# A change to a kernel

A Trainium2 kernel in Tile for eight cores. Each change is traced through the code before it is run; then its result is given, and at the end why.

## The inputs

From the reference program:

~~~python
kernel_name = 'mk_sandwich_d1_jaxref_r8_d1a82f'
~~~

The reference program's inputs, by name, type and shape, before any split over the cores:

~~~text
L0_attn_x: bfloat16 [8, 512, 128]
L0_attn_Wq: bfloat16 [128, 128]
L0_attn_Wk1: bfloat16 [128, 128]
L0_attn_Wk2: bfloat16 [128, 128]
L0_attn_Wv: bfloat16 [128, 128]
L0_attn_Wo: bfloat16 [128, 128]
L0_attn_lambda_logit: bfloat16 [16]
L0_ffn_gate_w: bfloat16 [8, 128]
L0_ffn_w1: bfloat16 [8, 128, 352]
L0_ffn_w2: bfloat16 [8, 352, 128]
L0_ffn_w3: bfloat16 [8, 128, 352]
L0_ffn_sw1: bfloat16 [128, 192]
L0_ffn_sw2: bfloat16 [192, 128]
L0_ffn_sw3: bfloat16 [128, 192]
~~~

## The kernel

This version passes the check below. Lines that stand in the diff are not repeated here, as marked.

~~~python
import ml_dtypes
import numpy as np
import concourse.bass as bass
from concourse import mybir
from concourse.libnrt import PhysicalAddress, get_dma_mask_from_physical, logical_to_physical_core_id
BF = mybir.dt.bfloat16
F32 = mybir.dt.float32
I32 = mybir.dt.int32
ACT = mybir.ActivationFunctionType
ALU = mybir.AluOpType
B, T, D, H, HD = 8, 512, 128, 16, 8
NT = T // 128
NE, EH, SH = 8, 352, 192
SCALE = HD ** -0.5
EPS = 1e-5
ZLOW, ZHIGH = 1e-13, 1e13
def input_shard_spec():
    return {"L0_attn_x": (("core_a", "core_b", "hbm"), None, None)}
def _constants():
    ident = np.eye(128, dtype=np.float32)
    sel = np.zeros((128, 4, 128), np.float32)
    for i in range(4):
        for g in range(4):
            for d in range(HD):
                sel[(4 * i + g) * HD + d, g, 32 * i + d] = 1
    bias = np.zeros((128, 2), np.float32)
    bias[np.arange(4) * 32 + 8, 0] = 1
    bias[np.arange(4) * 32 + 9, 1] = 1
    return np.concatenate([ident, sel.reshape(128, 512), bias], 1).astype(ml_dtypes.bfloat16)
def kernel(tc, ins, outs):
    nc = tc.nc
    out = outs[0]
    x = ins["L0_attn_x"]
    w = {k: ins["L0_attn_" + k] for k in ("Wq", "Wk1", "Wk2", "Wv", "Wo")}
    lamx = ins["L0_attn_lambda_logit"]
    f = {k: ins["L0_ffn_" + k] for k in ("gate_w", "w1", "w2", "w3", "sw1", "sw2", "sw3")}
    cdram = nc.inline_tensor(_constants(), name="own_consts")
    with (
        tc.sbuf_pool(name="c", bufs=1) as C,
        tc.sbuf_pool(name="s", bufs=3) as SM,
        tc.sbuf_pool(name="d", bufs=2) as W2,
        tc.sbuf_pool(name="m", bufs=4) as W3,
        tc.psum_pool(name="big", bufs=2) as PB,
        tc.psum_pool(name="misc", bufs=2) as PM,
        tc.psum_pool(name="one", bufs=2) as PO,
    ):
        xs = C.tile([128, NT, D], BF, name="xs")
        cst = C.tile([128, 642], BF, name="cst")
        wn = {k: C.tile([128, 128], BF, name="wn_" + k) for k in w}
        lam = C.tile([128, H], BF, name="lam_in")
        gwn = C.tile([NE, 128], BF, name="gwn")
        xr = x[0].rearrange("(t p) d -> p t d", p=128)
        nc.sync.dma_start(out=xs[:], in_=xr)
        nc.scalar.dma_start(out=cst[:], in_=cdram[:, :])
        nc.sync.dma_start(out=wn["Wq"][:], in_=w["Wq"][:, :])
        nc.gpsimd.dma_start(out=wn["Wk1"][:], in_=w["Wk1"][:, :])
        nc.sync.dma_start(out=wn["Wk2"][:], in_=w["Wk2"][:, :])
        nc.scalar.dma_start(out=wn["Wv"][:], in_=w["Wv"][:, :])
        nc.sync.dma_start(out=lam[:], in_=lamx[:].partition_broadcast(128))
        nc.sync.dma_start(out=wn["Wo"][:], in_=w["Wo"][:, :])
        last_small = nc.sync.dma_start(out=gwn[:], in_=f["gate_w"][:, :])
        w1 = C.tile([128, NE, EH], BF, name="w1")
        w3 = C.tile([128, NE, EH], BF, name="w3")
        w2 = C.tile([128, NE, 3, 128], BF, name="w2")
        sw1 = C.tile([128, 256], BF, name="sw1")
        sw3 = C.tile([128, 256], BF, name="sw3")
        sw2 = C.tile([128, 2, 128], BF, name="sw2")
        def load_experts():
            nc.gpsimd.memset(sw1[:, SH:], 0.0)
            nc.gpsimd.memset(sw3[:, SH:], 0.0)
            nc.gpsimd.memset(sw2[64:128, 1, :], 0.0)
            nc.sync.dma_start(out=w1[:], in_=f["w1"].rearrange("e d f -> d e f"))
            nc.sync.dma_start(out=w3[:], in_=f["w3"].rearrange("e d f -> d e f"))
            nc.sync.dma_start(out=sw1[:, :SH], in_=f["sw1"][:, :])
            nc.sync.dma_start(out=sw3[:, :SH], in_=f["sw3"][:, :])
            for c in range(2):
                nc.sync.dma_start(out=w2[:, :, c, :],
                                  in_=f["w2"][:, c * 128:(c + 1) * 128, :].rearrange("e p d -> p e d"))
            nc.sync.dma_start(out=w2[0:96, :, 2, :], in_=f["w2"][:, 256:352, :].rearrange("e p d -> p e d"))
            nc.sync.dma_start(out=sw2[:, 0, :], in_=f["sw2"][0:128, :])
            nc.sync.dma_start(out=sw2[0:64, 1, :], in_=f["sw2"][128:192, :])
            nc.sync.dma_start(out=every[:, :, :], in_=x[:, :, :].to_broadcast([B - 1, T, D]))
        ident = cst[:, 0:128]
        sel = cst[:, 128:640]
        nhalf = C.tile([128, NT], F32, name="nhalf")
        nc.gpsimd.memset(nhalf[:], -0.5)
        ones = C.tile([128, 1], BF, name="ones")
        nc.gpsimd.memset(ones[:], 1.0)
# ... lines 89 to 95 stand in the diff
        nc.scalar.activation(warm[:], warm[:], ACT.Exp)
        def rstd(var, n, tag):
            v = SM.tile([128, n], F32, name="v_" + tag)
            nc.vector.tensor_scalar(v[:], var, EPS, None, ALU.add)
            r = SM.tile([128, n], F32, name="r_" + tag)
            nc.gpsimd.tensor_tensor(r[:], v[:], nhalf[:, 0:n], ALU.pow)
            return r
        def stats(src, tag):
            st = SM.tile([128, 6], F32, name="st_" + tag)
            nc.vector.bn_stats(st[:], src)
            mv = SM.tile([128, 2], F32, name="mv_" + tag)
            nc.vector.bn_aggr(mv[:], st[:])
            return mv, rstd(mv[:, 1:2], 1, tag)
        wt = {}
        for n, k in enumerate(("Wq", "Wk1", "Wk2")):
            ps = PB.tile([128, 512], F32, name="big")
            nc.tensor.matmul(ps[:], lhsT=wn[k][:], rhs=sel, start=True, stop=True)
            wt[k] = C.tile([128, 4, 128], BF, name="wt_" + k)
            nc.scalar.copy(wt[k][:].rearrange("p g c -> p (g c)"), ps[:])
        mv1 = C.tile([128, NT, 2], F32, name="mv1")
        for t in range(NT):
            st = SM.tile([128, 6], F32, name="st1")
            nc.vector.bn_stats(st[:], xs[:, t, :])
            nc.vector.bn_aggr(mv1[:, t, :], st[:])
        r1 = rstd(mv1[:, :, 1], NT, "x")
        xn = C.tile([128, NT, D], BF, name="xn")
        xT_ps = PM.tile([128, NT, 128], BF, name="misc")
        for t in range(NT):
            nc.vector.tensor_scalar(xn[:, t, :], xs[:, t, :], mv1[:, t, 0:1], r1[:, t:t + 1], ALU.subtract, ALU.mult)
            nc.tensor.transpose(xT_ps[:, t, :], xn[:, t, :], ident)
        xT = C.tile([128, T], BF, name="xT")
        for n in range(2):
            (nc.vector.tensor_copy, nc.scalar.copy)[n](
                xT[:, n * 256:(n + 1) * 256], xT_ps[:, 2 * n:2 * n + 2].rearrange("p t q -> p (t q)"))
        kb = C.tile([128, 2], F32, name="kbias")
# ... lines 131 to 137 stand in the diff
            for _ in range(count):
                k, g = order.pop(0)
                pool = next(banks)
                ps = pool.tile([128, 512], F32, name="misc" if pool is PM else "OM")
                nc.tensor.matmul(ps[:], lhsT=wt[("Wq", "Wk1", "Wk2")[k]][:, g, :], rhs=xT[:], start=True, stop=True)
                if k == 0:
                    nc.vector.tensor_copy(QT[:, g, :], ps[:])
                elif k == 1 and g < 2:
                    nc.scalar.activation(KT[0][:, g, :], ps[:], ACT.Identity, bias=kb[:, 0:1])
                else:
                    nc.vector.tensor_scalar(KT[k - 1][:, g, :], ps[:], kb[:, k - 1:k], None, ALU.add)
# ... lines 149 to 161 stand in the diff
            nc.vector.tensor_scalar(lamb[:], lamt[:], 0.5, 0.5, ALU.mult, ALU.add)
            ps = PM.tile([128, 128], BF, name="misc")
            nc.tensor.transpose(ps[:], wn["Wo"][:], ident)
            st = SM.tile([128, 6], F32, name="st_w")
# ... lines 166 to 179 stand in the diff
        OM = {}
        rbs = {}
        xfT = {}
        combs = {}
        def scores(j, i0, g0, t):
            nk, ng = j + 1, NG[j + 1]
            S = PB.tile([128, 2, 512], F32, name="big")
            for s in range(ng):
                for k in range(nk):
                    for b in range(2):
                        i, g = i0 + b, g0 + s
                        nc.tensor.matmul(
                            S[:, b, (s * nk + k) * 128:(s * nk + k + 1) * 128],
                            lhsT=KT[t][32 * i:32 * i + 32, g, k * 128:(k + 1) * 128],
                            rhs=QT[32 * i:32 * i + 32, g, j * 128:(j + 1) * 128],
                            start=True, stop=True)
            last_exp[0] = nc.scalar.activation(
                E[j][t][:, i0:i0 + 2, g0:g0 + ng, :],
                S[:, :, 0:ng * nk * 128].rearrange("p b (s k) -> p b s k", s=ng),
                ACT.Exp, scale=SCALE)
            dg = E[j][t][:, i0:i0 + 2, g0:g0 + ng, j * 128:nk * 128]
            nc.gpsimd.affine_select(
                out=dg, in_=dg, pattern=[[0, 2], [0, ng], [1, 128]], compare_op=ALU.is_ge,
                fill=0.0, base=0, channel_multiplier=-1)
        def values_of(j, i0, g0, t):
            nk, ng = j + 1, NG[j + 1]
            if g0 == 0 and t == 0:
                OM[j, i0] = PO.tile([128, 2, 8, HD + 1], F32, name="OM")
            O = OM[j, i0]
            for b in range(2):
                for s in range(ng):
                    i, g = i0 + b, g0 + s
                    h = 4 * i + g
                    for k in range(nk):
                        nc.tensor.matmul(
                            O[:, t, h - 4 * i0, :], lhsT=E[j][t][:, i, g, k * 128:(k + 1) * 128],
                            rhs=V[:, k, h, :], start=k == 0, stop=k == j)
        Osb = C.tile([128, NT, 2, H, HD + 1], F32, name="Osb")
        MSb = C.tile([128, NT, H], F32, name="MSb")
        MS = {}
        def drain(j, i0):
            nc.scalar.copy(Osb[:, j, :, 4 * i0:4 * i0 + 8, :], OM[j, i0][:])
        def drain_sums(j, i0):
            nc.scalar.copy(MSb[:, j, 4 * i0:4 * i0 + 8], MS[j, i0][:])
        def ratio(j, i0):
            O = Osb[:, j]
            if i0 == 0:
                rbs[j] = C.tile([128, H], BF, name=f"rb{j}")
            hs = slice(4 * i0, 4 * i0 + 8)
            rz = SM.tile([128, 8], F32, name="rz")
            nc.vector.reciprocal(rz[:], O[:, 1, hs, HD])
            rl = SM.tile([128, 8], F32, name="rl")
            nc.vector.tensor_tensor(rl[:], O[:, 0, hs, HD], rz[:], ALU.mult)
            nc.vector.tensor_tensor(rbs[j][:, hs], rl[:], lamb[:, hs], ALU.mult)
        def spread(j, i0):
            rb = rbs[j]
            Rs = W2.tile([128, 8, 128], BF, name="Rs")
            out = []
            for b in range(2):
                R = PM.tile([128, 4, 128], F32, name="misc")
                for g in range(4):
# ... lines 241 to 251 stand in the diff
            nk = j + 1
            Ms[j, i] = W3.tile([128, 4, nk, 128], BF, name="M")
            e2 = E[j][1][:, i].rearrange("p g (k q) -> p g k q", k=nk)
            nc.vector.tensor_tensor(Ms[j, i][:], e2, R.unsqueeze(2).to_broadcast([128, 4, nk, 128]), ALU.mult)
        def maxima(j, i):
            M = Ms[j, i]
            nc.vector.tensor_tensor(M[:], M[:], E[j][0][:, i].rearrange("p g (k q) -> p g k q", k=j + 1), ALU.max)
        def sums(j, i):
            M = Ms[j, i]
            i0 = i & 2
            if i == i0:
                MS[j, i0] = PM.tile([128, 8], F32, name="misc")
            for g in range(4):
                h = 4 * (i - i0) + g
                for k in range(j + 1):
                    nc.tensor.matmul(MS[j, i0][:, h:h + 1], lhsT=M[:, g, k], rhs=ones[:],
                                     start=k == 0, stop=k == j)
        n2s, dds, yTs, xfTs, combs, xes, Ys = {}, {}, {}, {}, {}, {}, {}
# ... lines 270 to 277 stand in the diff
            nc.vector.tensor_tensor(n2s[p][:, pairs[p].index(j)], O[:, 0, :, 0:HD], n1[:, :, 0:HD], ALU.subtract)
            bb = SM.tile([128, H], F32, name="bb")
            nc.vector.tensor_tensor(bb[:], O[:, 0, :, HD], n1[:, :, HD], ALU.add)
            cc = SM.tile([128, H], F32, name="cc")
            nc.vector.scalar_tensor_tensor(cc[:], MSb[:, j], 2.0, bb[:], ALU.mult, ALU.subtract)
# ... lines 283 to 427 stand in the diff
                nc.vector.tensor_tensor(mine[:, j, :], yn[:], x1[:, j, :], ALU.add)
        flag = C.tile([1, 1], I32, name="flag")
        def judge():
            z = Osb[:, :, :, :, HD]
            hi = SM.tile([128, 1], F32, name="hi")
            nc.vector.tensor_reduce(hi[:], z, mybir.AxisListType.XYZ, ALU.max)
            lo = SM.tile([128, 1], F32, name="lo")
            nc.vector.tensor_reduce(lo[:], z, mybir.AxisListType.XYZ, ALU.min)
            low = SM.tile([128, 1], F32, name="low")
            nc.vector.tensor_scalar(low[:], lo[:], ZLOW, None, ALU.is_lt)
            bad = SM.tile([128, 1], BF, name="bad")
            nc.vector.scalar_tensor_tensor(bad[:], hi[:], ZHIGH, low[:], ALU.is_gt, ALU.add)
            ps = PM.tile([128, 1], F32, name="misc")
            nc.tensor.matmul(ps[0:1, :], lhsT=bad[:], rhs=ones[:], start=True, stop=True)
            nc.vector.tensor_copy(flag[:], ps[0:1, :])
        def row_maxima(j):
            nk = j + 1
            stage = C.tile([128, 4, 128], BF, name="stage")
            nc.vector.memset(stage[:], 0.0)
            for i in range(4):
                for g in range(4):
                    for t in range(2):
                        ps = PM.tile([128, 512], F32, name="misc")
                        nc.tensor.matmul(ps[:, 0:nk * 128], lhsT=QT[32 * i:32 * i + 32, g, j * 128:(j + 1) * 128],
                                         rhs=KT[t][32 * i:32 * i + 32, g, 0:nk * 128], start=True, stop=True)
                        sr = SM.tile([128, 512], F32, name="sr")
                        nc.vector.tensor_copy(sr[:, 0:nk * 128], ps[:, 0:nk * 128])
                        dg = sr[:, j * 128:nk * 128]
                        nc.gpsimd.affine_select(out=dg, in_=dg, pattern=[[-1, 128]], compare_op=ALU.is_ge,
                                                fill=-3e38, base=0, channel_multiplier=1)
                        m = SM.tile([128, 1], F32, name="rowmax")
                        nc.vector.tensor_reduce(m[:], sr[:, 0:nk * 128], mybir.AxisListType.X, ALU.max)
                        r = 32 * i + 8 + t
                        nc.vector.tensor_scalar(stage[:, g, r:r + 1], m[:], -1.0, None, ALU.mult)
            ps = PM.tile([128, 4, 128], F32, name="misc")
            for g in range(4):
# ... lines 464 to 469 stand in the diff
            OM.clear()
            for j in reversed(range(NT)):
                row_maxima(j)
                for i0 in (0, 2):
                    for g0 in range(0, 4, NG[j + 1]):
                        for t in range(2):
                            scores(j, i0, g0, t)
                            values_of(j, i0, g0, t)
                    drain(j, i0)
                    ratio(j, i0)
                    for b, r in enumerate(spread(j, i0)):
                        scale(j, i0 + b, r)
                        maxima(j, i0 + b)
                        sums(j, i0 + b)
                    drain_sums(j, i0)
# ... lines 485 to 496 stand in the diff
                finish(p)
        units = [(j, i0, g0, t) for j, i0 in ((3, 0), (3, 2), (0, 0), (0, 2), (2, 0), (2, 2), (1, 0), (1, 2))
                 for g0 in range(0, 4, NG[j + 1]) for t in range(2)]
        NU = len(units)
        LAG = 3
        due = {}
        def at(n, fn, *args):
            due.setdefault(n, []).append((fn, args))
        Rs = {}
        def spread_to(j, i0):
            for b, r in enumerate(spread(j, i0)):
                Rs[j, i0 + b] = r
        def scale_by(j, i):
            scale(j, i, Rs[j, i])
# ... lines 511 to 518 stand in the diff
            (1, 2): (44, 45, 45, (46, 46), (46, 46), (47, 47), 48),
        }
        for (j, i0), v in halves.items():
            at(v[0], drain, j, i0)
            at(v[1], ratio, j, i0)
        for (j, i0), (_, _, b_, c, d, e, s) in halves.items():
            at(b_, spread_to, j, i0)
            for b in range(2):
                at(c[b], scale_by, j, i0 + b)
                at(d[b], maxima, j, i0 + b)
                at(e[b], sums, j, i0 + b)
            at(s, drain_sums, j, i0)
        av = {}
        for u in range(NU):
            s = u + LAG if u < 40 else (43, 43, 44, 44)[u - 40]
            av.setdefault(s, []).append(u)
# ... lines 535 to 558 stand in the diff
            project(4)
            n = 0
            while n < NU or due:
                if n < NU:
                    scores(*units[n])
                if n == 1:
                    values()
                if n == 0:
                    load_experts()
                project(start.get(n, 0))
                if n == 5:
                    small_weights()
                for u in av.get(n, ()):
                    values_of(*units[u])
                for fn, args in due.pop(n, []):
                    fn(*args)
                n += 1
        unsafe = nc.values_load(flag[0:1, 0:1], engines=[mybir.EngineType.PE, mybir.EngineType.DVE,
                                                         mybir.EngineType.Activation, mybir.EngineType.Pool],
                                min_val=0, max_val=256,
                                skip_runtime_bounds_check_because="a count of at most 2 for each of 128 partitions")
        with tc.If(unsafe > 0, preferred_fallthrough_block=False):
            redo()
        with tc.collective(replica_groups=[list(range(8))], shared_outs=[every[:]], sems=1) as cc:
            (recv,) = cc.sems
            for arm in tc.SwitchCoreId([mybir.EngineType.Pool], n=128):
                rank = arm.logical % 8
                phys = [logical_to_physical_core_id(arm.logical - rank + r, arm.node_id_4) for r in range(8)]
                masks = [get_dma_mask_from_physical(p, phys[0]) for p in phys]
                if rank == 0:
                    cc.wait_entry_barrier(synchronizes=[every[:]])
                    cc.wait_inc(recv, sum(bin(m).count("1") for m in masks[1:]), acquire=[every[:]])
                else:
                    pa = PhysicalAddress.from_phys(phys[0], node_id=arm.node_id_4)
                    cc.remote_dma(
                        every[rank - 1].rearrange("(t p) d -> p t d", p=128), mine[:],
                        remote_sem=recv, pid=pa.pnc, routing_id=pa.rid, dma_engine_mask=masks[rank])
        nc.sync.dma_start(out=out[0].rearrange("(t p) d -> p t d", p=128), in_=mine[:])
        nc.sync.dma_start(out=out[1:8], in_=every[:, :, :])
~~~

## The check

Each version is built for the chip and then run in the instruction-level simulator with its race detector on. The run must end, and the outputs must be finite and agree with the reference within bounds. A version can fail by a data race, a semaphore race, a deadlock, NaN or inf, wrong values, a read of memory that it has not written, or a refusal by the build. The simulator fills memory that was never written with NaN and refuses most reads of bytes that still belong to an earlier tile. Tile gives a tile its slot at its first write; tiles of one tag take their slots in the order in which the code first writes them, while other ready work may be reordered; a deadlock over slots is found when the kernel is built.

## Change 1, to the kernel above

~~~diff
--- before.py
+++ after.py
@@ -89,7 +89,7 @@
         V = C.tile([128, NT, H, HD + 1], BF, name="V")
         nc.gpsimd.memset(V[:, :, :, HD:HD + 1], 1.0)
         every = nc.dram_tensor("every_rows", [B - 1, T, D], BF)
-        zrow = C.tile([1, 256], BF, name="zrow")
+        zrow = C.tile([1, 384], BF, name="zrow")
         nc.gpsimd.memset(zrow[:], 0.0)
         warm = C.tile([128, 1], F32, name="warm")
         nc.gpsimd.memset(warm[:], 0.0)
@@ -131,7 +131,7 @@
         nc.vector.tensor_copy(kb[:], cst[:, 640:642])
         QT = C.tile([128, 4, T], BF, name="QT")
         KT = [C.tile([128, 4, T], BF, name=f"KT{t}") for t in range(2)]
-        wvo = C.tile([128, 2, 128], BF, name="wvo")
+        wv = C.tile([128, 128], BF, name="wv")
         order = [(k, g) for g in range(4) for k in range(3)]
         banks = iter([PM, PM, PO, PO, PM, PM, PO, PM, PM, PO, PM, PM])
         def project(count):
@@ -149,13 +149,15 @@
         def values():
             ps = PM.tile([128, 128], BF, name="misc")
             nc.tensor.transpose(ps[:], wn["Wv"][:], ident)
-            nc.vector.tensor_copy(wvo[:, 0, :], ps[:])
+            nc.vector.tensor_copy(wv[:], ps[:])
             ps = PM.tile([128, NT, 128], F32, name="misc")
             for t in range(NT):
-                nc.tensor.matmul(ps[:, t], lhsT=xT[:, t * 128:(t + 1) * 128], rhs=wvo[:, 0, :], start=True, stop=True)
+                nc.tensor.matmul(ps[:, t], lhsT=xT[:, t * 128:(t + 1) * 128], rhs=wv[:], start=True, stop=True)
             nc.vector.tensor_copy(V[:, :, :, 0:HD], ps[:].rearrange("p t (h d) -> p t h d", d=HD))
         lamb = C.tile([128, H], F32, name="lamb")
         gwT = C.tile([128, NE], BF, name="gwT")
+        wo = C.tile([128, 128 + NE], BF, name="wo")
+        xg = C.tile([128, NT, NE], F32, name="xg")
         def small_weights():
             lamt = C.tile([128, H], F32, name="lamt")
             nc.scalar.activation(lamt[:], lam[:], ACT.Tanh, scale=0.5)
@@ -166,14 +168,28 @@
             nc.vector.bn_stats(st[:], ps[:])
             mv = SM.tile([128, 2], F32, name="mv_w")
             nc.vector.bn_aggr(mv[:], st[:])
-            nc.vector.tensor_scalar(wvo[:, 1, :], ps[:], mv[:, 0:1], None, ALU.subtract)
+            nc.vector.tensor_scalar(wo[:, 0:128], ps[:], mv[:, 0:1], None, ALU.subtract)
+            st = SM.tile([NE, 6], F32, name="st_g")
+            nc.vector.bn_stats(st[:], gwn[:])
+            mv = SM.tile([NE, 2], F32, name="mv_g")
+            nc.vector.bn_aggr(mv[:], st[:])
+            gwc = C.tile([NE, 128], BF, name="gwc")
+            nc.vector.tensor_scalar(gwc[:], gwn[:], mv[:, 0:1], None, ALU.subtract)
             ps = PM.tile([128, NE], BF, name="misc")
-            nc.tensor.transpose(ps[:], gwn[:], cst[0:NE, 0:NE])
+            nc.tensor.transpose(ps[:], gwc[:], cst[0:NE, 0:NE])
             nc.vector.tensor_copy(gwT[:], ps[:])
+            ps = PM.tile([128, NT + 1, NE], F32, name="misc")
+            nc.tensor.matmul(ps[:, NT], lhsT=wn["Wo"][:], rhs=gwT[:], start=True, stop=True)
+            for t in range(NT):
+                nc.tensor.matmul(ps[:, t], lhsT=xT[:, t * 128:(t + 1) * 128], rhs=gwT[:], start=True, stop=True)
+            nc.vector.tensor_copy(wo[:, 128:128 + NE], ps[:, NT])
+            sd = SM.tile([128, NT], F32, name="sd")
+            nc.vector.scalar_tensor_tensor(sd[:], mv1[:, :, 1], EPS, r1[:], ALU.add, ALU.mult)
+            nc.vector.tensor_tensor(xg[:], ps[:, 0:NT], sd[:].unsqueeze(2).to_broadcast([128, NT, NE]), ALU.mult)
         x1 = C.tile([128, NT, D], F32, name="x1")
         mine = C.tile([128, NT, D], BF, name="mine")
         last_exp = [None]
-        pairs = {1: (0, 3), 0: (1, 2)}
+        pairs = {1: (0, 3, 2), 0: (1,)}
         pair_of = {j: p for p, js in pairs.items() for j in js}
         NG = {4: 1, 3: 1, 2: 2, 1: 4}
         E = {j: [C.tile([128, 4, 4, (j + 1) * 128], BF, name=f"E{j}{t}") for t in range(2)] for j in range(NT)}
@@ -241,11 +257,11 @@
                     h = 4 * (i0 + b) + g
                     nc.tensor.matmul(R[:, g, :], lhsT=rb[:, h:h + 1].to_broadcast([128, 128]), rhs=ident,
                                      start=True, stop=True)
-                if True:
-                    nc.scalar.copy(Rs[:, 4 * b:4 * b + 4], R[:])
-                    out.append(Rs[:, 4 * b:4 * b + 4])
-                else:
+                if j == 0:
                     out.append(R[:])
+                    continue
+                (nc.vector.tensor_copy if j == 3 else nc.scalar.copy)(Rs[:, 4 * b:4 * b + 4], R[:])
+                out.append(Rs[:, 4 * b:4 * b + 4])
             return out
         Ms = {}
         def scale(j, i, R):
@@ -270,8 +286,8 @@
         def difference(j):
             p = pair_of[j]
             if p not in n2s:
-                n2s[p] = C.tile([128, 2, H, HD], F32, name=f"n2{p}")
-                dds[p] = C.tile([128, 2, H], F32, name=f"dd{p}")
+                n2s[p] = C.tile([128, len(pairs[p]), H, HD], F32, name=f"n2{p}")
+                dds[p] = C.tile([128, len(pairs[p]), H], F32, name=f"dd{p}")
             O = Osb[:, j]
             n1 = SM.tile([128, H, HD + 1], F32, name="n1")
             nc.vector.tensor_tensor(n1[:], O[:, 1], rbs[j][:].unsqueeze(2).to_broadcast([128, H, HD + 1]), ALU.mult)
@@ -283,145 +299,174 @@
             nc.vector.scalar_tensor_tensor(dds[p][:, pairs[p].index(j)], O[:, 0, :, HD], 1e-6, cc[:], ALU.mult, ALU.max)
         aos = {}
         def normalize(p):
-            wd = SM.tile([128, 2, H], F32, name="wd")
+            nb = len(pairs[p])
+            wd = SM.tile([128, nb, H], F32, name="wd")
             nc.vector.reciprocal(wd[:], dds[p][:])
-            aos[p] = C.tile([128, 2, H, HD], BF, name=f"ao{p}")
-            nc.vector.tensor_tensor(aos[p][:], n2s[p][:], wd[:].unsqueeze(3).to_broadcast([128, 2, H, HD]), ALU.mult)
+            aos[p] = C.tile([128, nb, H, HD], BF, name=f"ao{p}")
+            nc.vector.tensor_tensor(aos[p][:], n2s[p][:], wd[:].unsqueeze(3).to_broadcast([128, nb, H, HD]), ALU.mult)
         aTs = {}
+        def bank(p, shape, dt):
+            return (PM, PO)[p == 0].tile(shape, dt, name=("misc", "OM")[p == 0])
         def flip_out(p):
-            ps = (PM, PO)[p == 0].tile([128, 2, 128], BF, name=("misc", "OM")[p == 0])
-            for b in range(2):
+            nb = len(pairs[p])
+            ps = bank(p, [128, nb, 128], BF)
+            for b in range(nb):
                 nc.tensor.transpose(ps[:, b], aos[p][:, b].rearrange("p h d -> p (h d)"), ident)
-            aTs[p] = C.tile([128, 2, 128], BF, name=f"aT{p}")
+            aTs[p] = C.tile([128, nb, 128], BF, name=f"aT{p}")
             nc.scalar.copy(aTs[p][:], ps[:])
-        def stats2(get, tag):
-            mv = SM.tile([128, 2, 2], F32, name="mv_" + tag)
-            sts = [SM.tile([128, 6], F32, name="st_" + tag) for b in range(2)]
-            for b in range(2):
+        def stats_of(nb, get, tag):
+            mv = SM.tile([128, nb, 2], F32, name="mv_" + tag)
+            sts = [SM.tile([128, 6], F32, name=f"st_{tag}{b}") for b in range(nb)]
+            for b in range(nb):
                 nc.vector.bn_stats(sts[b][:], get(b))
-            for b in range(2):
+            for b in range(nb):
                 nc.vector.bn_aggr(mv[:, b], sts[b][:])
-            return mv, rstd(mv[:, :, 1], 2, tag)
-        xfs, ys = {}, {}
+            return mv, rstd(mv[:, :, 1], nb, tag)
+        xfs, ys, ths = {}, {}, {}
         def project_out(p):
-            y = (PM, PO)[p == 0].tile([128, 2, 128], F32, name=("misc", "OM")[p == 0])
-            for b in range(2):
-                nc.tensor.matmul(y[:, b], lhsT=aTs[p][:, b], rhs=wvo[:, 1, :], start=True, stop=True)
-            ys[p] = y, *stats2(lambda b: y[:, b], "a")
+            nb = len(pairs[p])
+            y = bank(p, [128, nb, 128 + NE], F32)
+            for b in range(nb):
+                nc.tensor.matmul(y[:, b], lhsT=aTs[p][:, b], rhs=wo[:], start=True, stop=True)
+            ys[p] = y, *stats_of(nb, lambda b: y[:, b, 0:128], "a")
         def residual(p):
             y, mv, rs = ys[p]
-            for b in range(2):
-                j = pairs[p][b]
-                nc.vector.scalar_tensor_tensor(x1[:, j, :], y[:, b], rs[:, b:b + 1], xs[:, j, :], ALU.mult, ALU.add)
-            ys[p] = stats2(lambda b: x1[:, pairs[p][b], :], "b")
+            for b, j in enumerate(pairs[p]):
+                nc.vector.scalar_tensor_tensor(x1[:, j, :], y[:, b, 0:128], rs[:, b:b + 1], xs[:, j, :],
+                                               ALU.mult, ALU.add)
+            ys[p] = y, rs, *stats_of(len(pairs[p]), lambda b: x1[:, pairs[p][b], :], "b")
+        def route(p):
+            nb = len(pairs[p])
+            y, rs, _, _ = ys[p]
+            lg = SM.tile([128, nb, NE], F32, name=f"lg{p}")
+            for b, j in enumerate(pairs[p]):
+                nc.vector.scalar_tensor_tensor(lg[:, b], y[:, b, 128:128 + NE], rs[:, b:b + 1], xg[:, j, :],
+                                               ALU.mult, ALU.add)
+            mx = SM.tile([128, nb, 8], F32, name=f"mx{p}")
+            for b in range(nb):
+                nc.vector.max(mx[:, b], lg[:, b])
+            ls = SM.tile([128, nb, NE], F32, name=f"ls{p}")
+            nc.vector.tensor_tensor(ls[:], lg[:], mx[:, :, 0:1].to_broadcast([128, nb, NE]), ALU.subtract)
+            mk = SM.tile([128, nb, NE], F32, name=f"mk{p}")
+            nc.vector.tensor_tensor(mk[:], lg[:], mx[:, :, 1:2].to_broadcast([128, nb, NE]), ALU.is_ge)
+            ths[p] = ls, mk
         def norm_in(p):
-            mv, rs = ys[p]
-            xfs[p] = C.tile([128, 2, D], BF, name=f"xf{p}")
-            for b in range(2):
-                nc.vector.tensor_scalar(xfs[p][:, b], x1[:, pairs[p][b], :], mv[:, b, 0:1], rs[:, b:b + 1],
+            nb = len(pairs[p])
+            _, _, mv, rs = ys[p]
+            xfs[p] = C.tile([128, nb, D], BF, name=f"xf{p}")
+            for b, j in enumerate(pairs[p]):
+                nc.vector.tensor_scalar(xfs[p][:, b], x1[:, j, :], mv[:, b, 0:1], rs[:, b:b + 1],
                                         ALU.subtract, ALU.mult)
         def flip_in(p):
-            ps = (PM, PO)[p == 0].tile([128, 2, 128], BF, name=("misc", "OM")[p == 0])
-            for b in range(2):
+            nb = len(pairs[p])
+            ps = bank(p, [128, nb, 128], BF)
+            for b in range(nb):
                 nc.tensor.transpose(ps[:, b], xfs[p][:, b], ident)
-            xfTs[p] = C.tile([128, 2, 128], BF, name=f"xfT{p}")
+            xfTs[p] = C.tile([128, nb, 128], BF, name=f"xfT{p}")
             nc.vector.tensor_copy(xfTs[p][:], ps[:])
-        ths = {}
-        def route(p):
-            lg = (PM, PO)[p == 0].tile([128, 2, NE], F32, name=("misc", "OM")[p == 0])
-            for b in range(2):
-                nc.tensor.matmul(lg[:, b], lhsT=xfTs[p][:, b], rhs=gwT[:], start=True, stop=True)
-            mx = SM.tile([128, 2, 8], F32, name="mx")
-            for b in range(2):
-                nc.vector.max(mx[:, b], lg[:, b])
-            ls = SM.tile([128, 2, NE], F32, name="ls")
-            nc.vector.tensor_tensor(ls[:], lg[:], mx[:, :, 0:1].to_broadcast([128, 2, NE]), ALU.subtract)
-            mk = SM.tile([128, 2, NE], F32, name="mk")
-            nc.vector.tensor_tensor(mk[:], lg[:], mx[:, :, 1:2].to_broadcast([128, 2, NE]), ALU.is_ge)
-            ths[p] = ls, mk
         def squash(p):
+            nb = len(pairs[p])
             ls, mk = ths[p]
-            th = SM.tile([128, 2, NE], F32, name="th")
-            nc.scalar.activation(th[:], ls[:], ACT.Tanh, scale=0.5)
+            rs = ys[p][3]
+            lz = SM.tile([128, nb, NE], F32, name=f"lz{p}")
+            nc.vector.tensor_tensor(lz[:], ls[:], rs[:].unsqueeze(2).to_broadcast([128, nb, NE]), ALU.mult)
+            th = SM.tile([128, nb, NE], F32, name=f"th{p}")
+            nc.scalar.activation(th[:], lz[:], ACT.Tanh, scale=0.5)
             ths[p] = th, mk
         def combine(p):
+            nb = len(pairs[p])
             th, mk = ths[p]
-            dn = SM.tile([128, 2, NE], F32, name="dn")
+            dn = SM.tile([128, nb, NE], F32, name=f"dn{p}")
             nc.vector.tensor_scalar(dn[:], th[:], -1.0, 1.0, ALU.mult, ALU.add)
-            rd = SM.tile([128, 2, NE], F32, name="rd")
+            rd = SM.tile([128, nb, NE], F32, name=f"rd{p}")
             nc.vector.reciprocal(rd[:], dn[:])
-            ex = SM.tile([128, 2, NE], F32, name="ex")
+            ex = SM.tile([128, nb, NE], F32, name=f"ex{p}")
             nc.vector.scalar_tensor_tensor(ex[:], th[:], 1.0, rd[:], ALU.add, ALU.mult)
-            zs = SM.tile([128, 2], F32, name="zs")
+            zs = SM.tile([128, nb], F32, name=f"zs{p}")
             nc.vector.tensor_reduce(zs[:], ex[:], mybir.AxisListType.X, ALU.add)
-            zr = SM.tile([128, 2], F32, name="zr")
+            zr = SM.tile([128, nb], F32, name=f"zr{p}")
             nc.vector.reciprocal(zr[:], zs[:])
-            em = SM.tile([128, 2, NE], F32, name="em")
+            em = SM.tile([128, nb, NE], F32, name=f"em{p}")
             nc.vector.tensor_tensor(em[:], ex[:], mk[:], ALU.mult)
-            combs[p] = C.tile([128, 2, NE], BF, name=f"comb{p}")
-            nc.vector.tensor_tensor(combs[p][:], em[:], zr[:].unsqueeze(2).to_broadcast([128, 2, NE]), ALU.mult)
+            combs[p] = C.tile([128, nb, NE], BF, name=f"comb{p}")
+            nc.vector.tensor_tensor(combs[p][:], em[:], zr[:].unsqueeze(2).to_broadcast([128, nb, NE]), ALU.mult)
+        CAP = {p: (8, 4, 2)[len(js) - 1] for p, js in pairs.items()}
+        def split(ps, p, m):
+            q = len(pairs[p]) * 128
+            if q == 384:
+                return ps[:, 0:m, 0:q]
+            return ps[:].rearrange("p a b -> p (a b)").rearrange("p (s q) -> p s q", q=q)[:, 0:m]
         def weigh(p, e0):
+            nb, m = len(pairs[p]), CAP[p]
             if e0 == 0:
-                xes[p] = C.tile([128, NE, 2, 128], BF, name=f"xe{p}")
-            CB = PB.tile([128, 4, 2, 128], F32, name="big")
-            for e in range(4):
-                for b in range(2):
-                    nc.tensor.matmul(CB[:, e, b], lhsT=combs[p][:, b, e0 + e:e0 + e + 1].to_broadcast([128, 128]),
+                xes[p] = C.tile([128, NE, nb * 128], BF, name=f"xe{p}")
+            CB = split(PB.tile([128, 2, 512], F32, name="big"), p, m)
+            for e in range(m):
+                for b in range(nb):
+                    nc.tensor.matmul(CB[:, e, b * 128:(b + 1) * 128],
+                                     lhsT=combs[p][:, b, e0 + e:e0 + e + 1].to_broadcast([128, 128]),
                                      rhs=ident, start=True, stop=True)
-            nc.scalar.copy(xes[p][:, e0:e0 + 4], CB[:])
+            nc.scalar.copy(xes[p][:, e0:e0 + m], CB)
         def weigh_by(p, e0):
-            nc.vector.tensor_tensor(xes[p][:, e0:e0 + 4], xes[p][:, e0:e0 + 4],
-                                    xfTs[p][:].unsqueeze(1).to_broadcast([128, 4, 2, 128]), ALU.mult)
+            nb, m = len(pairs[p]), CAP[p]
+            xt = xfTs[p][:].rearrange("p b q -> p (b q)")
+            nc.vector.tensor_tensor(xes[p][:, e0:e0 + m], xes[p][:, e0:e0 + m],
+                                    xt.unsqueeze(1).to_broadcast([128, m, nb * 128]), ALU.mult)
         nosync = mybir.DependencyInfo(mybir.DependencyClass.NoSync, mybir.DependencyReason.DATA)
         full = [(e, c, 128) for e in range(NE) for c in range(2)]
         part = [(e, 2, 96) for e in range(NE)]
-        groups = [[(NE, 0, 128), (NE, 1, 128)]] + [full[n:n + 4] for n in range(0, 16, 4)] + [part[0:4], part[4:8]]
-        NG2 = len(groups)
+        groups = {p: [[(NE, 0, 128), (NE, 1, 128)]] + [full[n:n + m] for n in range(0, 16, m)]
+                  + [part[n:n + m] for n in range(0, 8, m)] for p, m in CAP.items()}
         def upw(ws, shared, e, c, n):
             return shared[:, c * 128:c * 128 + n] if e == NE else ws[:, e, c * 128:c * 128 + n]
         sgs, hhs = {}, {}
+        def blocks(p, name):
+            q = len(pairs[p]) * 128
+            t = W3.tile([128, 1024], BF, name=name)
+            return t[:, 0:CAP[p] * q].rearrange("p (s q) -> p s q", q=q)
         def gate(p, gi):
-            grp = groups[gi]
-            n, m = grp[0][2], len(grp)
+            grp = groups[p][gi]
+            n, m, w = grp[0][2], len(grp), CAP[p] // 2
             xt = xfTs[p][:].rearrange("p b q -> p (b q)")
-            sg = W3.tile([128, 4, 256], BF, name="sg")
-            for h in range(0, m, 2):
-                G = PM.tile([128, 2, 256], F32, name="misc")
-                for s, (e, c, _) in enumerate(grp[h:h + 2]):
+            sg = blocks(p, "sg")
+            for h in range(0, m, w):
+                G = split(PM.tile([128, 1, 512], F32, name="misc"), p, min(w, m - h))
+                for s, (e, c, _) in enumerate(grp[h:h + w]):
                     nc.tensor.matmul(G[0:n, s, :], lhsT=upw(w1, sw1, e, c, n), rhs=xt, start=True, stop=True)
-                si = nc.scalar.activation(sg[0:n, h:h + 2], G[0:n], ACT.Silu)
+                si = nc.scalar.activation(sg[0:n, h:min(h + w, m)], G[0:n], ACT.Silu)
                 if last_exp[0] is not None:
                     tc.add_manual_dep(si.ins, last_exp[0].ins.name, nosync, reason="one table switch")
             sgs[p, gi] = sg
         def up(p, gi):
-            grp = groups[gi]
+            grp = groups[p][gi]
             n, m = grp[0][2], len(grp)
-            hh = W3.tile([128, 4, 256], BF, name="hh")
-            U = PB.tile([128, 4, 256], F32, name="big")
+            xt = xfTs[p][:].rearrange("p b q -> p (b q)")
+            hh = blocks(p, "hh")
+            U = split(PB.tile([128, 2, 512], F32, name="big"), p, m)
             for s, (e, c, _) in enumerate(grp):
-                rhs = xfTs[p][:] if e == NE else xes[p][:, e]
                 nc.tensor.matmul(U[0:n, s, :], lhsT=upw(w3, sw3, e, c, n),
-                                 rhs=rhs.rearrange("p b q -> p (b q)"), start=True, stop=True)
-            nc.vector.tensor_tensor(hh[0:n, 0:m], U[0:n, 0:m], sgs[p, gi][0:n, 0:m], ALU.mult)
+                                 rhs=xt if e == NE else xes[p][:, e], start=True, stop=True)
+            nc.vector.tensor_tensor(hh[0:n, 0:m], U[0:n], sgs[p, gi][0:n, 0:m], ALU.mult)
             hhs[p, gi] = hh
         def down(p, gi):
-            grp = groups[gi]
+            nb = len(pairs[p])
+            grp = groups[p][gi]
             n = grp[0][2]
+            last = gi == len(groups[p]) - 1
             if gi == 0:
-                Ys[p] = PO.tile([128, 2, 128], F32, name="OM")
-                nc.tensor.matmul(Ys[p][:], lhsT=zrow[:, 0:128], rhs=zrow[:], start=True, stop=False)
+                Ys[p] = PO.tile([128, nb, 128], F32, name="OM")
+                nc.tensor.matmul(Ys[p][:], lhsT=zrow[:, 0:128], rhs=zrow[:, 0:nb * 128], start=True, stop=False)
             for s, (e, c, _) in enumerate(grp):
-                for b in range(2):
+                for b in range(nb):
                     nc.tensor.matmul(Ys[p][:, b], lhsT=hhs[p, gi][0:n, s, b * 128:(b + 1) * 128],
                                      rhs=sw2[0:n, c, :] if e == NE else w2[0:n, e, c, :],
-                                     start=False, stop=gi == NG2 - 1 and s == len(grp) - 1 and b == 1)
-            if gi == NG2 - 1:
-                fin[p] = stats2(lambda b: Ys[p][:, b], "c")
+                                     start=False, stop=last and s == len(grp) - 1 and b == nb - 1)
+            if last:
+                fin[p] = stats_of(nb, lambda b: Ys[p][:, b], "c")
         fin = {}
         def finish(p):
             mv, rs = fin[p]
-            for b in range(2):
-                j = pairs[p][b]
+            for b, j in enumerate(pairs[p]):
                 yn = SM.tile([128, D], F32, name="yn")
                 nc.vector.tensor_scalar(yn[:], Ys[p][:, b], mv[:, b, 0:1], rs[:, b:b + 1],
                                         ALU.subtract, ALU.mult)
@@ -464,6 +509,7 @@
                 nc.tensor.matmul(ps[:, g], lhsT=stage[:, g, :], rhs=ident, start=True, stop=True)
             q = QT[:, :, j * 128:(j + 1) * 128]
             nc.vector.tensor_tensor(q, q, ps[:], ALU.add)
+        CHAIN = (normalize, flip_out, project_out, residual, route, norm_in, flip_in, squash, combine)
         def redo():
             last_exp[0] = None
             n2s.clear()
@@ -485,12 +531,12 @@
                 difference(j)
             last_exp[0] = None
             for p in (1, 0):
-                for fn in (normalize, flip_out, project_out, residual, norm_in, flip_in, route, squash, combine):
+                for fn in CHAIN:
                     fn(p)
-                for e in range(0, NE, 4):
+                for e in range(0, NE, CAP[p]):
                     weigh(p, e)
                     weigh_by(p, e)
-                for gi in range(NG2):
+                for gi in range(len(groups[p])):
                     gate(p, gi)
                     up(p, gi)
                     down(p, gi)
@@ -511,8 +557,8 @@
         halves = {
             (3, 0): (10, 11, 12, (14, 16), (15, 17), (18, 19), 20),
             (3, 2): (18, 19, 20, (22, 24), (23, 25), (26, 27), 28),
-            (0, 0): (20, 21, 22, (26, 26), (26, 26), (28, 28), 29),
-            (0, 2): (22, 23, 24, (27, 28), (27, 28), (30, 30), 31),
+            (0, 0): (20, 21, 25, (25, 25), (25, 25), (28, 28), 29),
+            (0, 2): (22, 23, 27, (27, 27), (27, 27), (30, 30), 31),
             (2, 0): (30, 31, 32, (33, 35), (34, 36), (38, 39), 40),
             (2, 2): (38, 39, 40, (41, 42), (41, 43), (44, 45), 46),
             (1, 0): (42, 43, 43, (44, 44), (44, 45), (46, 46), 47),
@@ -535,24 +581,24 @@
         for j, n in ((3, 29), (0, 32), (2, 46), (1, 48)):
             at(n, difference, j)
         def chain(p, *slots):
-            for fn, n in zip((normalize, flip_out, project_out, residual, norm_in, flip_in, route, squash, combine), slots):
+            for fn, n in zip(CHAIN, slots):
                 at(n, fn, p)
-        def experts(p, gates, ups, downs):
-            for gi in range(NG2):
-                at(gates[gi], gate, p, gi)
-                at(ups[gi], up, p, gi)
-                at(downs[gi], down, p, gi)
-            at(downs[-1] + 1, finish, p)
+        def experts(p, g, u, d):
+            for gi in range(len(groups[p])):
+                at(g + gi, gate, p, gi)
+                at(u + gi, up, p, gi)
+                at(d + gi, down, p, gi)
+            at(d + len(groups[p]), finish, p)
         def weighs(p, *slots):
-            for e, n in zip(range(0, NE, 4), slots):
+            for e, n in zip(range(0, NE, CAP[p]), slots):
                 at(n, weigh, p, e)
                 at(n + 1, weigh_by, p, e)
-        chain(1, 32, 33, 34, 36, 37, 38, 39, 40, 41)
-        chain(0, 48, 49, 50, 51, 52, 52, 53, 54, 54)
-        weighs(1, 43, 44)
-        weighs(0, 55, 55)
-        experts(1, range(44, 51), range(46, 53), range(48, 55))
-        experts(0, range(53, 60), (55, 57, 58, 59, 60, 61, 62), (57, 59, 60, 61, 62, 63, 64))
+        chain(1, 46, 46, 47, 48, 48, 49, 49, 50, 50)
+        weighs(1, 51, 51, 52, 52)
+        chain(0, 49, 50, 51, 52, 53, 53, 54, 55, 55)
+        weighs(0, 57)
+        experts(1, 51, 53, 55)
+        experts(0, 58, 61, 63)
         at(58, judge)
         start = {0: 2, 1: 2, 2: 2, 3: 1, 4: 1}
         with tc.manual_schedule(engines={mybir.EngineType.Pool}):
~~~

### Trace

1. Hunks in order.
 - `zrow` grows from 256 to 384 columns.
 - `wvo` splits into `wv` and `wo` [128,136]. `values` reads `wv`; new `xg` [128,4,8] and `gwc` [8,128].
 - `small_weights` centres the gate weight, folds it through Wo, and fills `xg` (PM tag "misc").
 - `pairs` becomes {1:(0,3,2), 0:(1,)}.
 - `spread` returns PSUM for j=0 and copies on VectorE for j=3.
 - `difference` to `finish` take `nb` blocks. Routing reads extra columns of `y`. `CAP`, `split`, `blocks` and per-p `groups` shape the expert tiles (tags "big", "misc", "sg", "hh", "OM").
 - `CHAIN` is shared with `redo`.
 - The tick tables change.

2. `zrow`: does the zeroing matmul cover Ys? For p=1, `rhs=zrow[:, 0:nb * 128]` is [1,384] and Ys[1] is [128,3,128] fp32, 1536 bytes, in one bank. The unchanged memset fills all of `zrow`. One `start=True` opens the bank, and every later matmul has `start=False`. For p=0 the width is 128. The accumulation scheme holds.

3. Weight split. `wv` is written by `nc.vector.tensor_copy(wv[:], ps[:])` in `values` before its only use as rhs. `wo[:, 0:128]` and `wo[:, 128:128 + NE]` are both written in `small_weights` at tick 5; `project_out(1)` reads them at tick 47. All 136 columns have a writer.

4. Is the folded gate the same number?
 - `gwc` is each gate row minus its mean, so gwc·LN(x1) = gwc·x1 times the second rstd.
 - Wo is [out,in]. `lhsT=wn["Wo"][:], rhs=gwT[:]` gives Woᵀ·gwcᵀ, [in,8], matching `wo` rows. Because `gwc` is centred, using uncentred Wo there agrees with the centred 128 columns.
 - `xT` holds normalised x. `sd` = (var+EPS)·r1 is the standard deviation, so `xg` = gwc·x.
 - `lg` = y·rs + xg = gwc·x1. The positive factor `rs=ys[p][3]` multiplies in `squash`, so the top-2 mask is unaffected by delaying it.
 The formula agrees. Extra bf16 roundings of `gwc` and the folded weight are small, although a near tie in the top two could resolve differently.

5. Operands in `small_weights`. `gwc` [8,128] transposes against an 8×8 identity into [128,8] bf16, an even count at unit step. The next tile is [128,5,8] fp32, 160 bytes. Its five single matmuls each use start and stop, and a later start clears bits, not data, as the Trainium skill's PSUM page states. VectorE takes one PSUM input, `ps[:, 0:NT]`, with `sd` in SBUF. `mv1` and `r1` are written before `xn`; r_x has only one tile. Legal and initialised.

6. `spread` at j=0. The two R tiles [128,4,128] take both PM banks until `scale` reads them; `scale` then has PSUM R and SBUF E, one PSUM input. Can PM jam? At tick 27, MS[3,2] (first written at 26) holds a slot, R(0,2) b=0 takes the other, and b=1 must wait. `scale_by(0,2)` on VectorE needs only R0 and an M slot, and drain_sums(3,2) needs no PM. Either one releases a bank. M slots: M(3,2) was freed at 26 and M(3,3) by `sums(3,3)`, which stands earlier in tick 27; M(0,0) and M(0,1) are live, so two slots remain for (0,2). In `redo`, scale b=0 frees R0 before `sums` opens MS. No cycle. For j=0, `Rs` is a tile() that is never written; slots come at first write, so it takes none.

7. Tick order of the attention tail. difference(2) at 46 follows drain_sums(2,2) at 46 because halves are registered first, and normalize(1) at 46 is registered after it. Indices in p=1: j=0→0, 3→1, 2→2, all written at 32, 29 and 46. difference(1) is at 48 and normalize(0) at 49. Every producer is traced before its reader.

8. `project_out`: `y` [128,3,136] fp32 is 1632 bytes; b=2 spans bytes 1088 to 1632, inside one bank. `route` at 48 runs after `residual`, which keeps `y` and `rs` in the tuple. PM order at 46 to 49: MS[1,0], flip_out, MS[1,2], y, flip_in. Each is released by a drain, a copy or route, none of which needs a later PM tile. The rstd powers run on Pool after tick-43 selects, in program order, and depend only on earlier work.

9. `split`. For p=1, CAP is 2 and q=384: `ps[:, 0:m, 0:q]` puts one 384-column block in each bank. For p=0, CAP is 8 and q=128: four blocks per bank, none crossing. In `gate`, p=1 uses w=1 and a [128,1,384] view; p=0 uses w=4, and its shared group gives min(4,2)=2, matching `sg[0:n, 0:2]`. The p=0 full groups run h=0 and 4. `blocks` uses 768 or 1024 of 1024 columns. `hh[0:n, 0:m]`, `U[0:n]` and `sg` agree, and 96-row groups read only 96 rows. Shapes fit.

10. Groups: p=1 has 1+8+4=13, p=0 has 1+2+1=4. Ticks: p=1 gates 51–63, ups 53–65, downs 55–67, finish 68; p=0 gates 58–61, ups 61–64, downs 63–66, finish 67. Weighs for p=1 at 51,51,52,52 have multiplies done by 53; the first expert up is 54. weigh(0,0) at 57 and its multiply at 58 precede up(0,1) at 62. First, middle and last all have their data.

11. Do "sg" slots (4) deadlock where the parts overlap? After tick 59 the live ones are (1,7),(1,8),(0,0),(0,1). At 60 up(1,7) frees one, gate(1,9) takes it, and gate(0,2) is a fifth. It holds both PM banks waiting for up(1,8) or up(0,0). These need "big" and "hh", not PM. "hh" at 61: down(1,6) frees, leaving (1,7), then (1,8),(0,0); at 62 exactly four. Even by strict rotation gate(0,2) waits on up(0,0), whose sg is already written; gate(0,3) on up(0,1); gate(1,12) on up(0,2). Each wait points to an earlier gate's consumer, and these ups need "big" and "hh", not PM or a new "sg" tile, so it is a delay, not a cycle.

12. PO tail: flip_in(0) at 54 precedes Ys[1] at 55 and Ys[0] at 63; two slots suffice. judge at 58 takes one PM tile, released by its copy. xe sizes are 6144 and 2048 bytes against 4096 twice, and other growth is small.

13. `redo` uses CHAIN, CAP and `groups[p]`, with `wo` and `xg` still resident. `n2s.clear()` makes both `n2s` and `dds` be created anew at the new widths.

14. Weighing. No certain fault was met. The riskiest new accesses are gate(0,2)'s fifth "sg" tile, closed by `hhs[p, gi] = hh` of the earlier up needing no PM, and the reordered routing arithmetic, closed by `lz` multiplying in the second rstd. Residual doubt lies in slot pressure and near-tie routing. The forecast is a pass.

Verdict before the run: it passes the check (chance of passing: 77 in 100).

### Result

The version passed the check.

## Why change 1 passed

A near version deadlocked:

~~~text
concourse.bass_interp.DeadlockException: Deadlock detected!
Tile M_950 (needed by I-951, InstTensorTensor from kernel.py::271) is waiting for a slot of tag 'M' (without tag= or offset=, a tile's tag is its name) of pool 'm' (bufs=4); all of that tag's slots are held by M_802, M_852, M_913, M_916.
Tile misc_896 (needed by I-897, InstMatmult from kernel.py::283) is waiting for a slot of tag 'misc' (without tag= or offset=, a tile's tag is its name) of pool 'misc' (bufs=2); all of that tag's slots are held by misc_855, misc_860.
[cut]
~~~

From that version to this one:

~~~diff
--- before.py
+++ after.py
@@ -558,6 +558,6 @@
             (3, 0): (10, 11, 12, (14, 16), (15, 17), (18, 19), 20),
             (3, 2): (18, 19, 20, (22, 24), (23, 25), (26, 27), 28),
-            (0, 0): (20, 21, 22, (26, 26), (26, 26), (28, 28), 29),
-            (0, 2): (22, 23, 24, (27, 28), (27, 28), (30, 30), 31),
+            (0, 0): (20, 21, 25, (25, 25), (25, 25), (28, 28), 29),
+            (0, 2): (22, 23, 27, (27, 27), (27, 27), (30, 30), 31),
             (2, 0): (30, 31, 32, (33, 35), (34, 36), (38, 39), 40),
             (2, 2): (38, 39, 40, (41, 42), (41, 43), (44, 45), 46),
~~~

The schedule could most easily have jammed where `if j == 0:` with `out.append(R[:])` leaves both R tiles in PSUM until `scale`. Tag "misc" has two slots and "M" has four.

Counting the printed lines, the near message names the multiply in `scale` (I-951) and the matmul in `sums` (I-897). With the old ticks, `spread(0, 2)` at 24 was first written before `sums(3, 2)` opened its MS tile at 26. So misc_855 and misc_860 are R(0,2), since ids five apart fit an R tile and its four matmuls with no copy between and they follow M_852 of (3,3), the `scale` that stands just before that spread; misc_896 is MS[3,2], and the four M tiles are those of (3,2), (3,3), (0,0) and (0,1). `scale` of (0,2), at 27, needs M_950. An M slot frees only after `sums(3, 2)`, which needs misc_896, whose slots free only after that `scale`. This is a cycle.

Now `(0, 2): (22, 23, 27, (27, 27), (27, 27), (30, 30), 31)` puts R(0,2) after MS[3,2], and at tick 27 `sums(3, 3)` also stands first. M(3,2) and M(3,3) are freed, MS holds one bank, and R(0,2) passes through the other, each `scale` following at once. The deciding rule, that tiles of one tag get slots in code order of first writes, comes from the settled check rules. The near version deadlocked while being built, so nothing reached a chip.

The trace in hindsight. The forecast was right, and step 6 decided it: it found both R tiles in PSUM, MS[3,2] written first at 26, and M(3,2) and M(3,3) freed before the M tiles of (0,2). It did not examine the earlier ticks, where the same tiles jam.

Recounted and holding: 44 units, 13 and 4 groups, 1632 bytes for `y`, the fifth "sg" tile at tick 60, four "hh" tiles at 62.

Step 14 ranked the "sg" overlap and the routing arithmetic as riskiest; the near run points to step 6's misc and M pair. The pass settles the slot doubts of steps 6 and 11 and, for the check's inputs, the near-tie routing doubt of step 4. Whether the run entered `redo` (step 13) is not shown.

To carry over. When a change leaves a result in PSUM instead of copying it out, list the first writes of that tag in code order and check that no slot's release needs another pool's slot whose own release needs a later tile of the first tag.
